# A change to a kernel

A Trainium2 kernel in Tile for eight cores. Each change is traced through the code before it is run; then its result is given, and at the end why.

## The inputs

From the reference program:

~~~python
kernel_name = 'mk_adj_preln_d2_adj_512_86c548'
def setup_float32(seed: int = 0):
    np.random.seed(seed)
    _w = jnp.asarray
    def _rec_inputs():
        import jax
        import jax.numpy as jnp
        _gk = jax.random.key(0)
        x = -0.0003929 + 0.9999 * jax.random.normal(jax.random.fold_in(_gk, 1), (32, 512, 512), jnp.float32)
        _w = (1.0 + jnp.arange(512, dtype=jnp.float32)) ** -0.5
        _w = _w / _w.mean()
        _pij = jnp.clip(0.0078125 * _w[:, None] * _w[None, :], 0.0, 1.0)
        _a = jax.random.uniform(jax.random.fold_in(_gk, 2), (512, 512)) < _pij
        _a = jnp.logical_or(_a, jnp.eye(512, dtype=bool))
        _af = _a.astype(jnp.float32)
        _af = _af * jax.random.uniform(jax.random.fold_in(_gk, 3), (512, 512), jnp.float32, 0.05, 1)
        adj = _af
        return x, adj
    x, adj = _rec_inputs()
    def _L0_gnn_setup():
        import jax, jax.numpy as jnp
        import numpy as np
        B, N, D, O = (8, 4096, 512, 512)
        key = jax.random.key(0)
        k1, k2, k3, k4 = jax.random.split(key, 4)
        x = jax.random.normal(k1, (B, N, D), dtype=jnp.float32)
        adj = jax.random.uniform(k2, (N, N), dtype=jnp.float32)
        weight = jax.random.normal(k3, (D, O), dtype=jnp.float32) * 0.02
        bias = jax.random.normal(k4, (O,), dtype=jnp.float32) * 0.02
        return {'x': x, 'adj': adj, 'weight': weight, 'bias': bias}
    _L0_gnn_all = _L0_gnn_setup()
    _L0_gnn_in = {k: v for k, v in _L0_gnn_all.items() if k in ('weight', 'bias', )}
    del _L0_gnn_all
    def _L1_gnn_setup():
        import jax, jax.numpy as jnp
        import numpy as np
        B, N, D, H = (4, 2048, 512, 8)
        HD = D // H
        key = jax.random.key(0)
        ks = jax.random.split(key, 10)
        x = jax.random.normal(ks[0], (B, N, D), dtype=jnp.float32)
        adj = (jax.random.uniform(ks[1], (N, N)) < 0.1).astype(jnp.float32)
        s = 1.0 / np.sqrt(D)
        Wq = jax.random.normal(ks[2], (D, D), dtype=jnp.float32) * s
        Wk = jax.random.normal(ks[3], (D, D), dtype=jnp.float32) * s
        Wv = jax.random.normal(ks[4], (D, D), dtype=jnp.float32) * s
        Wo = jax.random.normal(ks[5], (D, D), dtype=jnp.float32) * s
        bq = jnp.zeros((D,), jnp.float32)
        bk = jnp.zeros((D,), jnp.float32)
        bv = jnp.zeros((D,), jnp.float32)
        bo = jnp.zeros((D,), jnp.float32)
        return {'x': x, 'adj': adj, 'Wq': Wq, 'bq': bq, 'Wk': Wk, 'bk': bk, 'Wv': Wv, 'bv': bv, 'Wo': Wo, 'bo': bo}
    _L1_gnn_all = _L1_gnn_setup()
    _L1_gnn_in = {k: v for k, v in _L1_gnn_all.items() if k in ('Wq', 'bq', 'Wk', 'bk', 'Wv', 'bv', 'Wo', 'bo', )}
    del _L1_gnn_all
    return {
        "x": x,
        "adj": adj,
        "L0_gnn_weight": _L0_gnn_in["weight"],
        "L0_gnn_bias": _L0_gnn_in["bias"],
        "L1_gnn_Wq": _L1_gnn_in["Wq"],
        "L1_gnn_bq": _L1_gnn_in["bq"],
        "L1_gnn_Wk": _L1_gnn_in["Wk"],
        "L1_gnn_bk": _L1_gnn_in["bk"],
        "L1_gnn_Wv": _L1_gnn_in["Wv"],
        "L1_gnn_bv": _L1_gnn_in["bv"],
        "L1_gnn_Wo": _L1_gnn_in["Wo"],
        "L1_gnn_bo": _L1_gnn_in["bo"],
    }
def setup_inputs():
    return {k: jnp.asarray(v).astype(jnp.bfloat16) for k, v in setup_float32(0).items()}
~~~

## The kernel

This version passes the check below. Parts that the changes do not touch are left out, as marked.

~~~python
from concourse import bass, mybir
from concourse.masks import make_identity
from concourse.kernels.custom_comms.mesh import tile_mesh_allgather_device
from concourse.libnrt import PhysicalAddress, get_dma_mask_from_physical, logical_to_physical_core_id
FP32 = mybir.dt.float32
BF16 = mybir.dt.bfloat16
ACT = mybir.ActivationFunctionType
ALU = mybir.AluOpType
AX = mybir.AxisListType
P = 128
T = 4
N = 512
H = 8
HD = 64
NB = 4
EPS = 1e-5
LIMIT = 1e15
def input_shard_spec():
    return {"x": (("core_a", "core_b", "hbm"), None, None)}
def kernel(tc, ins, outs):
    from contextlib import ExitStack
    nc = tc.nc
    x, adj, out = ins["x"], ins["adj"], outs[0]
    with ExitStack() as stack:
        pool = lambda name, bufs, **k: stack.enter_context(tc.tile_pool(name=name, bufs=bufs, **k))
        const = pool("const", 1)
        one = pool("one", 1)
        work = pool("work", 2)
        small = pool("small", 3)
        ppool = pool("pp", 12)
        xpool = pool("xx", 3)
        psS = stack.enter_context(tc.psum_pool(name="psS", bufs=2))
        psM = stack.enter_context(tc.psum_pool(name="psM", bufs=3))
        psO = stack.enter_context(tc.psum_pool(name="psO", bufs=1))
        xs = [const.tile([P, T, N], BF16, name=f"xt{b}") for b in range(NB)]
        x_v = [x[b, :, :].rearrange("(t p) d -> p t d", p=P) for b in range(NB)]
        adj_n = const.tile([P, T, N], BF16, name="adj_n")
        adj_v = adj[:, :].rearrange("(t p) m -> p t m", p=P)
        W = {}
        def load_w(k, eng):
            w = const.tile([P, T, N], BF16, name="w_" + k)
            eng.dma_start(out=w[:], in_=ins[k][:, :].rearrange("(t p) o -> p t o", p=P))
            W[k] = w
        x_tile = lambda t, eng: eng.dma_start(out=xs[0][:, t, :], in_=x_v[0][:, t, :])
        x_tile(0, nc.sync)
        x_tile(2, nc.scalar)
        x_tile(1, nc.sync)
        x_tile(3, nc.scalar)
        nc.sync.dma_start(out=adj_n[:, 0:2, :], in_=adj_v[:, 0:2, :])
        nc.scalar.dma_start(out=adj_n[:, 2:4, :], in_=adj_v[:, 2:4, :])
        b0 = const.tile([P, N], BF16, name="b0")
        load_w("L0_gnn_weight", nc.sync)
        nc.scalar.dma_start(out=b0[:], in_=ins["L0_gnn_bias"][:].partition_broadcast(P))
        load_w("L1_gnn_Wq", nc.sync)
        load_w("L1_gnn_Wk", nc.sync)
        load_w("L1_gnn_Wv", nc.sync)
        nc.sync.dma_start(out=xs[1][:], in_=x_v[1])
        load_w("L1_gnn_Wo", nc.sync)
        bo = const.tile([P, N], BF16, name="bo")
        nc.sync.dma_start(out=bo[:], in_=ins["L1_gnn_bo"][:].partition_broadcast(P))
        nc.sync.dma_start(out=xs[2][:], in_=x_v[2])
        nc.sync.dma_start(out=xs[3][:], in_=x_v[3])
        pid = nc.sync.partition_id()
        ident = const.tile([P, P], BF16, name="ident")
        make_identity(nc, ident[:])
        halves = const.tile([P, T], FP32, name="halves")
        nc.gpsimd.memset(halves[:], -0.5)
        bcol = const.tile([P, 3, T], BF16, name="bcol")
        for i, k in enumerate(("L1_gnn_bq", "L1_gnn_bk", "L1_gnn_bv")):
            nc.gpsimd.dma_start(out=bcol[:, i, :], in_=ins[k][:].rearrange("(t p) -> p t", p=P))
        bcf = const.tile([P, 3, T], FP32, name="bcf")
        chk = const.tile([P, NB, 48], FP32, name="chk")
        zeros = const.tile([P, N], BF16, name="zeros")
        nc.vector.memset(zeros[:], 0.0)
        ones = const.tile([1, P], BF16, name="ones")
        nc.vector.memset(ones[:], 1.0)
        ones_sq = const.tile([P, P], BF16, name="ones_sq")
        nc.gpsimd.memset(ones_sq[:], 1.0)
        now = [0.0]
        pend = []
        seq = [0]
        def at(dt, fn):
            seq[0] += 1
            pend.append((now[0] + dt, seq[0], fn))
        def adv(dt):
            end = now[0] + dt
            while True:
                due = [e for e in pend if e[0] <= end]
                if not due:
                    break
                e = min(due, key=lambda e: e[:2])
                pend.remove(e)
                now[0] = max(now[0], e[0])
                e[2]()
            now[0] = end
        done = set()
        def need(*keys):
            for k in keys:
                while k not in done:
                    adv(0.1)
        def flush():
            while pend:
                adv(1.0)
        adjT = const.tile([P, T, N], BF16, name="adjT")
        ET = const.tile([P, T, N], BF16, name="ET")
        bo2 = const.tile([P, N], FP32, name="bo2")
        vaug = []
        for i in range(2):
            v = const.tile([P, T, H, HD + 1], BF16, name=f"vaug{i}")
            nc.gpsimd.memset(v[:, :, :, HD : HD + 1], 1.0)
            vaug.append(v)
        def transpose4(dst, src, evac):
            ps = psM.tile([P, T, P], BF16, name="mm")
            for c in range(T):
                nc.tensor.transpose(ps[:, c, :], src[:, c * P : (c + 1) * P], ident[:])
            adv(0.3)
            evac(dst, ps[:])
        def group(lhs, rhs, evac, i):
            ps = psM.tile([P, N], FP32, name="mm")
            for c in range(T):
                nc.tensor.matmul(ps[:], lhs(c, i), rhs(c), start=c == 0, stop=c == T - 1)
            adv(1.06)
            evac(i, ps)
        e_n = one.tile([P, T, N], BF16, name="e_n")
        m_n = xpool.tile([P, T, N], FP32, name="x2")
        nmxs = {}
        def mask_rows(t):
            amax = small.tile([P, 1], FP32, name="amax")
            nc.vector.tensor_reduce(out=amax[:], in_=adj_n[:, t, :], axis=AX.X, op=ALU.max)
            nc.vector.tensor_scalar(m_n[:, t, :], adj_n[:, t, :], -1.0, 1e9, ALU.add, ALU.mult)
            nmxs[t] = small.tile([P, 1], FP32, name="nmx", bufs=4)
            nc.vector.tensor_scalar(nmxs[t][:], amax[:], -1.0, -1e9, ALU.add, ALU.mult)
        def mask_exp(t):
            nc.scalar.activation(e_n[:, t, :], m_n[:, t, :], ACT.Exp, bias=nmxs[t][:])
        def mask_T(t):
            ps = (psM if t else psO).tile([P, T, P], BF16, name="mm" if t else "O")
            for c in range(T):
                nc.tensor.transpose(ps[:, c, :], e_n[:, t, c * P : (c + 1) * P], ident[:])
            adv(0.3)
            nc.vector.tensor_copy(ET[:, :, t * P : (t + 1) * P], ps[:])
        bvb = const.tile([P, T, P], BF16, name="bvb")
        def make_bo2():
            group(
                lambda c, i: bvb[:, c, :],
                lambda c: W["L1_gnn_Wo"][:, c, :],
                lambda i, ps: nc.vector.tensor_tensor(bo2[:], ps[:], bo[:], ALU.add),
                0,
            )
        def ln_pair(srcs):
            st = small.tile([P, 2, 6], FP32, name="st2", bufs=4)
            mv = small.tile([P, 2, 2], FP32, name="mv2", bufs=4)
            ve = small.tile([P, 2], FP32, name="ve2", bufs=4)
            rs = small.tile([P, 2], FP32, name="rs2", bufs=4)
            for j in range(2):
                nc.vector.bn_stats(st[:, j, :], srcs[j])
            for j in range(2):
                nc.vector.bn_aggr(mv[:, j, :], st[:, j, :])
            nc.vector.tensor_scalar(ve[:], mv[:, :, 1], EPS, None, ALU.add)
            nc.gpsimd.tensor_tensor(rs[:], ve[:], halves[:, 0:2], ALU.pow)
            return mv, rs
        hs, xbs, yTs, hns, hTs, qs, ks, ys, oTs = ({} for _ in range(9))
        def tile_of(d, b, name, pool=None):
            if b not in d:
                d[b] = (pool or one).tile([P, T, N], BF16, name=name)
            return d[b]
        def ln1(b, t):
            xt = xs[b]
            h = tile_of(hs, b, "h", work)
            mv, rs = ln_pair([xt[:, t + j, :] for j in range(2)])
            nm = small.tile([P, 2], FP32, name="nm2", bufs=4)
            def mid():
                nc.vector.scalar_tensor_tensor(nm[:], mv[:, :, 0], -1.0, rs[:], ALU.mult, ALU.mult)
            def fin(j):
                nc.scalar.activation(h[:, t + j, :], xt[:, t + j, :], ACT.Relu, scale=rs[:, j : j + 1], bias=nm[:, j : j + 1])
                done.add(("h", b, t + j))
            at(2.6, mid)
            at(3.6, lambda: fin(0))
            at(4.8, lambda: fin(1))
        def add_b0(b, t):
            if t == 0:
                xbs[b] = xpool.tile([P, T, N], FP32, name="x2")
            nc.gpsimd.tensor_tensor(xbs[b][:, t, :], xs[b][:, t, :], b0[:], ALU.add)
        def add_bo2(b, t):
            nc.gpsimd.tensor_tensor(xbs[b][:, t, :], xbs[b][:, t, :], bo2[:], ALU.add)
        def yT_(b, i):
            yT = tile_of(yTs, b, "yT")
            need(*(("h", b, t) for t in range(T)))
            h = hs[b]
            group(lambda c, i: h[:, c, i * P : (i + 1) * P], lambda c: adjT[:, c, :], lambda i, ps: nc.scalar.copy(yT[:, i, :], ps[:]), i)
        def L0_(b, i):
            hn = tile_of(hns, b, "hn")
            xb, yT = xbs[b], yTs[b]
            def evac(i, ps):
                nc.vector.tensor_tensor(xb[:, i, :], ps[:], xb[:, i, :], ALU.add)
                if i % 2 == 0:
                    return
                mv, rs = ln_pair([xb[:, i - 1, :], xb[:, i, :]])
                def fin(j):
                    nc.vector.tensor_scalar(hn[:, i - 1 + j, :], xb[:, i - 1 + j, :], mv[:, j, 0:1], rs[:, j : j + 1], ALU.subtract, ALU.mult)
                    done.add(("hn", b, i - 1 + j))
                at(2.6, lambda: fin(0))
                at(2.7, lambda: fin(1))
            group(lambda c, i: yT[:, c, i * P : (i + 1) * P], lambda c: W["L0_gnn_weight"][:, c, :], evac, i)
        def hT_(b, t):
            need(("hn", b, t))
            hT = tile_of(hTs, b, "hT")
            transpose4(hT[:, :, t * P : (t + 1) * P], hns[b][:, t, :], lambda d, s: nc.scalar.activation(d, s, ACT.Relu))
        def qk_(b, i, j, on_dve):
            z = tile_of((qs, ks)[j], b, "qT" if j == 0 else "kT", work)
            w = W["L1_gnn_Wq" if j == 0 else "L1_gnn_Wk"]
            hT = hTs[b]
            def evac(i, ps):
                if on_dve:
                    nc.vector.tensor_scalar(z[:, i, :], ps[:], bcf[:, j, i : i + 1], None, ALU.add)
                else:
                    nc.scalar.activation(z[:, i, :], ps[:], ACT.Identity, bias=bcf[:, j, i : i + 1])
            group(lambda c, i: w[:, c, i * P : (i + 1) * P], lambda c: hT[:, c, :], evac, i)
        def q_(b, i):
            qk_(b, i, 0, False)
        def k_(b, i):
            qk_(b, i, 1, False)
        def v_(b, i):
            v, hT = vaug[b % 2], hTs[b]
            group(
                lambda c, i: hT[:, c, i * P : (i + 1) * P],
                lambda c: W["L1_gnn_Wv"][:, c, :],
                lambda i, ps: nc.vector.tensor_copy(v[:, i, :, 0:HD], ps[:].rearrange("p (h d) -> p h d", h=H)),
                i,
            )
        def scores(b, s):
# ... lines 231 to 233 left out
            for kt in (2 * kt2, 2 * kt2 + 1):
                ps = psS.tile([P, 2, N], FP32, name="S")
# ... lines 236 to 240 left out
            for n, (kt, ps) in enumerate(tiles):
                pe = work.tile([P, 2, N], BF16, name="pe", bufs=3)
                j = 4 * hp + kt
                nc.scalar.activation(pe[:], ps[:], ACT.Exp, scale=0.125, accum_out=chk[:, b, j : j + 1])
                pt = ppool.tile([P, 2, N], BF16, name="pt")
                pts.setdefault((b, hp), []).append(pt)
                def mult(pe=pe, pt=pt, kt=kt):
                    nc.vector.tensor_tensor(pt[:], pe[:], ET[:, kt, :].unsqueeze(1).to_broadcast([P, 2, N]), ALU.mult)
                    done.add(("p", b, hp, kt))
                at(1.2 + 0.95 * n, mult)
        def av(b, hd):
            need(*(("p", b, hd // 2, kt) for kt in range(T)))
            v, on, pt = vaug[b % 2], ons[b], pts[b, hd // 2]
            po = psO.tile([P, T, HD + 1], FP32, name="O")
            for qt in range(T):
                for kt in range(T):
                    nc.tensor.matmul(po[:, qt, :], pt[kt][:, hd % 2, qt * P : (qt + 1) * P], v[:, kt, hd, :], start=kt == 0, stop=kt == T - 1)
            adv(0.7)
            ri = chk[:, b, 16 + 4 * hd : 20 + 4 * hd].unsqueeze(2)
            nc.vector.reciprocal(ri, po[:, :, HD : HD + 1])
            nc.vector.tensor_tensor(on[:, :, hd, :], po[:, :, 0:HD], ri.to_broadcast([P, T, HD]), ALU.mult)
        def av_half(b, hp, qh):
            need(*(("p", b, hp, kt, qh) for kt in range(T)))
            v, on, pt = vaug[b % 2], ons[b], pts[b, hp, qh]
            po = psO.tile([P, 2, 2, HD + 1], FP32, name="O")
# ... lines 266 to 281 left out
        def scores_half(b, hp, qh):
            qT, kT = qs[b], ks[b]
            sets = []
            Q = N // 2
            for kt2 in range(2):
                ps = psS.tile([P, 2, 2, Q], FP32, name="S")
# ... lines 288 to 294 left out
            for n, (kt2, ps) in enumerate(sets):
                pe = work.tile([P, 2, 2, Q], BF16, name="pe", bufs=3)
                j = 4 * hp + 2 * qh + kt2
                nc.scalar.activation(pe[:], ps[:], ACT.Exp, scale=0.125, accum_out=chk[:, b, j : j + 1])
                pt = ppool.tile([P, 2, 2, Q], BF16, name="pt")
                pts.setdefault((b, hp, qh), []).append(pt)
                def mult(pe=pe, pt=pt, kt2=kt2):
                    nc.vector.tensor_tensor(
                        pt[:], pe[:], ET[:, 2 * kt2 : 2 * kt2 + 2, qh * Q : (qh + 1) * Q].unsqueeze(1).to_broadcast([P, 2, 2, Q]), ALU.mult
                    )
                    for kt in (2 * kt2, 2 * kt2 + 1):
                        done.add(("p", b, hp, kt, qh))
                at(1.2 + 0.95 * n, mult)
        def oT_(b, t):
            oT = tile_of(oTs, b, "oT")
            transpose4(oT[:, :, t * P : (t + 1) * P], ons[b][:, t, :, :].rearrange("p h d -> p (h d)"), nc.vector.tensor_copy if t % 2 else nc.scalar.copy)
        def Wo_(b, i):
            y = tile_of(ys, b, "y", work)
            oT, xb = oTs[b], xbs[b]
            group(
                lambda c, i: oT[:, c, i * P : (i + 1) * P],
                lambda c: W["L1_gnn_Wo"][:, c, :],
                lambda i, ps: nc.vector.tensor_tensor(y[:, i, :], ps[:], xb[:, i, :], ALU.add),
                i,
            )
        pieces = [(b, t, t + 2) for b in range(NB - 2) for t in (0, 2)] + [(b, t, t + 1) for b in (NB - 2, NB - 1) for t in range(T)]
        every = {(b, t0): nc.dram_tensor(f"every{b}_{t0}", [8, t1 - t0, P, N], BF16) for b, t0, t1 in pieces}
        phys_of = [[logical_to_physical_core_id(r, k, trn_type="TRN2") for r in range(128)] for k in range(2)]
        def send(b, t0, t1):
# ... lines 324 to 326 left out
            for arm in tc.SwitchCoreId([E.Pool], n=256):
# ... lines 328 to 340 left out
                else:
                    cc.wait_entry_barrier(synchronizes=[])
                    total = 0
                    for k in range(1, 8):
                        total += bin(get_dma_mask_from_physical(phys_of[arm.node_id_4 & 1][arm.logical + k], target)).count("1")
                    cc.wait_inc(sem, total, acquire=[dst[:, :, :, :]])
            outv = out[:, :, :].rearrange("(r b) (t p) d -> b r t p d", b=NB, p=P)[b]
            nc.sync.dma_start(out=outv[0, t0:t1, :, :].rearrange("t p d -> p t d"), in_=y[:, t0:t1, :], cond=pid == 0)
            return dst, outv
        def store(b, t0, t1, sent):
            dst, outv = sent
            n = t1 - t0
            nc.sync.dma_start(
                out=outv[1:8, t0:t1, :, :].rearrange("r t p d -> r (t p d)"),
                in_=dst[1:8, :, :, :].rearrange("r t p d -> r (t p d)"),
                cond=pid == 0,
            )
        E = mybir.EngineType
# ... lines 359 to 362 left out
        flag_mine = const.tile([P, 1], FP32, name="flag_mine")
        flag_all = const.tile([P, 8, 1], FP32, name="flag_all")
        flag = const.tile([P, 1], mybir.dt.int32, name="flag")
# ... lines 366 to 373 left out
        def ship(b, t0, t1):
            sent = send(b, t0, t1)
            store(b, t0, t1, sent)
        def S_(b, i):
            scores(b, i)
        def av_(b, hd):
            av(b, hd)
        def ln1_(b, i):
            ln1(b, i)
        def x0_(b, i):
            add_b0(b, i)
        def x2_(b, i):
            add_bo2(b, i)
        def ship_(b, i):
            at(0.8, lambda: ship(b, i, i + 2))
        def bo2_(b, i):
            if b == 0:
                make_bo2()
        def check_(b, i):
            ok = small.tile([P, NB * 48], BF16, name="ok", bufs=1)
            nc.vector.tensor_scalar(ok[:], chk[:].rearrange("p b k -> p (b k)"), LIMIT, None, ALU.is_le)
            row = small.tile([P, 1], BF16, name="okrow", bufs=1)
            nc.vector.tensor_reduce(out=row[:], in_=ok[:], axis=AX.X, op=ALU.min)
            ps = psM.tile([P, 1], FP32, name="mm")
            nc.tensor.matmul(ps[:], ones_sq[:], row[:], start=True, stop=True)
            def fin():
                nc.vector.tensor_scalar(flag_mine[:], ps[:], P - 0.5, None, ALU.is_lt)
                cc.remote_dma_broadcast_einops(flag_all[:], flag_mine[:], remote_sem=cc.sems[-1], repeat="R p f -> S p R f")
                cc.wait_inc(cc.sems[-1], 16, acquire=[flag_all[:]])
            at(0.3, fin)
        def window(b, plan):
            for f, d, i in plan:
                if 0 <= b + d < NB:
                    f(b + d, i)
        PLAN = (
# ... lines 409 to 417 left out
        def hS(b, i):
            scores_half(b, i % T, i // T)
        def avA(b, hp):
            av_half(b, hp, 0)
        def avB(b, hp):
            av_half(b, hp, 1)
        def tail_(b, i):
            at(0.8, lambda: ship(b, i, i + 1))
        def warm_(b, i):
            dummy(i)
        LAST = (
            b_(v_, 3) + b_(hS, 0) + b_(q_, 1) + p_(oT_, 0) + b_(k_, 1) + p_(oT_, 1) + p_(Wo_, 0) + p_(tail_, 0)
            + b_(hS, 1) + b_(q_, 2) + p_(oT_, 2) + b_(k_, 2) + p_(Wo_, 1) + p_(tail_, 1) + p_(oT_, 3)
            + b_(hS, 2) + b_(q_, 3) + b_(k_, 3) + p_(Wo_, 2) + p_(tail_, 2) + b_(avA, 0)
# ... lines 432 to 438 left out
        def dummy(n):
            ps = psM.tile([P, N], FP32, name="mm")
            for _ in range(n):
                nc.tensor.matmul(ps[:], zeros[:, 0:P], zeros[:], start=True, stop=True)
        def startup():
            h = tile_of(hs, 0, "h", work)
            yT = tile_of(yTs, 0, "yT")
            hn = tile_of(hns, 0, "hn")
            x2 = xbs[0] = xpool.tile([P, T, N], FP32, name="x2")
            def chain(src, relu):
                st = [small.tile([P, 6], FP32, name="st", bufs=8) for _ in range(T)]
                mv = [small.tile([P, 2], FP32, name="mv", bufs=8) for _ in range(T)]
                ve = [small.tile([P, 1], FP32, name="ve", bufs=8) for _ in range(T)]
                rs = [small.tile([P, 1], FP32, name="rs", bufs=8) for _ in range(T)]
                nm = [small.tile([P, 1], FP32, name="nm", bufs=8) for _ in range(T)]
                for t in range(T + 2):
                    if t < T:
                        nc.vector.bn_stats(st[t][:], src(t))
                        nc.vector.bn_aggr(mv[t][:], st[t][:])
                        nc.vector.tensor_scalar(ve[t][:], mv[t][:, 1:2], EPS, None, ALU.add)
                        nc.gpsimd.tensor_tensor(rs[t][:], ve[t][:], halves[:, 0:1], ALU.pow)
                    u = t - 1
                    if 0 <= u < T:
                        nc.vector.scalar_tensor_tensor(nm[u][:], mv[u][:, 0:1], -1.0, rs[u][:], ALU.mult, ALU.mult)
                        relu(u, rs[u][:], nm[u][:])
            def adj_T(t, copy):
                ps = psM.tile([P, T, P], BF16, name="mm")
                for c in range(T):
                    nc.tensor.transpose(ps[:, c, :], adj_n[:, t, c * P : (c + 1) * P], ident[:])
                copy(adjT[:, :, t * P : (t + 1) * P], ps[:])
            def relu_h(t, rs, nm):
                nc.scalar.activation(h[:, t, :], xs[0][:, t, :], ACT.Relu, scale=rs, bias=nm)
                if t == 0:
                    for u in range(3):
                        adj_T(u, nc.scalar.copy)
            dummy(8)
            chain(lambda t: xs[0][:, t, :], relu_h)
            adj_T(3, nc.vector.tensor_copy)
            l0 = [psM.tile([P, N], FP32, name="mm")[:] for _ in range(3)]
            def residual(i):
                nc.tensor.matmul(l0[i], ident[:], xs[0][:, i, :], start=True, stop=False)
                nc.tensor.matmul(l0[i], ones[:], b0[0:1, :], start=False, stop=False)
            for i in range(3):
                residual(i)
            for t in range(T):
                mask_rows(t)
            for t in range(T):
                mask_exp(t)
            pss = [psS.tile([P, 2, N], FP32, name="S") for _ in range(2)]
            for c in range(T):
                for i in range(T):
                    nc.tensor.matmul(pss[i // 2][:, i % 2, :], h[:, c, i * P : (i + 1) * P], adjT[:, c, :], start=c == 0, stop=c == T - 1)
            for i in range(T):
                (nc.vector.tensor_copy if i % 2 else nc.scalar.copy)(yT[:, i, :], pss[i // 2][:, i % 2, :])
            nc.vector.tensor_copy(bcf[:], bcol[:])
            nc.vector.tensor_copy(bvb[:], bcol[:, 2, :].unsqueeze(2).to_broadcast([P, T, P]))
            l0.append(psS.tile([P, 2, N], FP32, name="S")[:, 0, :])
            residual(3)
            rsn = []
            for t in range(T + 1):
                if t < T:
                    for c in range(T):
                        nc.tensor.matmul(l0[t], yT[:, c, t * P : (t + 1) * P], W["L0_gnn_weight"][:, c, :], start=False, stop=c == T - 1)
                    nc.scalar.copy(x2[:, t, :], l0[t])
                    st = small.tile([P, 6], FP32, name="st", bufs=8)
                    mv = small.tile([P, 2], FP32, name="mv", bufs=8)
                    ve = small.tile([P, 1], FP32, name="ve", bufs=8)
                    rs = small.tile([P, 1], FP32, name="rs", bufs=8)
                    nc.vector.bn_stats(st[:], l0[t])
                    nc.vector.bn_aggr(mv[:], st[:])
                    nc.vector.tensor_scalar(ve[:], mv[:, 1:2], EPS, None, ALU.add)
                    nc.gpsimd.tensor_tensor(rs[:], ve[:], halves[:, 0:1], ALU.pow)
                    rsn.append((mv, rs))
                if t:
                    mv, rs = rsn[t - 1]
                    nc.vector.tensor_scalar(hn[:, t - 1, :], l0[t - 1], mv[:, 0:1], rs[:], ALU.subtract, ALU.mult)
                    done.add(("hn", 0, t - 1))
            for t in range(T):
                mask_T(t)
                hT_(0, t)
                if t:
                    v_(0, t - 1)
                if t == 2:
                    ln1(1, 0)
            q_(0, 0)
            k_(0, 0)
            ln1(1, 2)
        with tc.manual_schedule(engines={E.PE, E.DVE, E.Activation, E.Pool}):
            startup()
            for b in range(NB):
                ons[b] = work.tile([P, T, H, HD], BF16, name="on")
                plan = list(PLAN if b < NB - 1 else LAST)
                window(b, plan)
            flush()
            nc.vector.tensor_reduce(out=flag[:], in_=flag_all[:].rearrange("p r f -> p (r f)"), axis=AX.X, op=ALU.max)
        cc_stack.close()
        def exact():
            msk = xpool.tile([P, T, N], FP32, name="x2")
            for t in range(T):
                nc.vector.tensor_scalar(msk[:, t, :], adj_n[:, t, :], -1.0, 1e9, ALU.add, ALU.mult)
            mine = nc.dram_tensor("exact_mine", [NB, T, P, N], BF16)
            full = nc.dram_tensor("exact_full", [8, NB, T, P, N], BF16)
            xt = xs[0]
            def gemm(lhs, rhs, evac):
                for i in range(T):
                    ps = psM.tile([P, N], FP32, name="mm")
                    for c in range(T):
                        nc.tensor.matmul(ps[:], lhs(c, i), rhs(c), start=c == 0, stop=c == T - 1)
                    evac(i, ps)
            def ln(dst, src):
                st = small.tile([P, 6], FP32, name="st", bufs=8)
                mv = small.tile([P, 2], FP32, name="mv", bufs=8)
                ve = small.tile([P, 1], FP32, name="ve", bufs=8)
                rs = small.tile([P, 1], FP32, name="rs", bufs=8)
                nc.vector.bn_stats(st[:], src)
                nc.vector.bn_aggr(mv[:], st[:])
                nc.vector.tensor_scalar(ve[:], mv[:, 1:2], EPS, None, ALU.add)
                nc.gpsimd.tensor_tensor(rs[:], ve[:], halves[:, 0:1], ALU.pow)
                nc.vector.tensor_scalar(dst, src, mv[:, 0:1], rs[:], ALU.subtract, ALU.mult)
                nc.vector.tensor_scalar(dst, dst, 0.0, None, ALU.max)
            with tc.For_i(0, NB, 1) as b:
                nc.sync.dma_start(out=xt[:], in_=x[bass.ds(b, 1), :, :].rearrange("o (t p) d -> p (o t) d", p=P))
                h = work.tile([P, T, N], BF16, name="h")
                yT = one.tile([P, T, N], BF16, name="yT")
                hn = one.tile([P, T, N], BF16, name="hn")
                hT = one.tile([P, T, N], BF16, name="hT")
                oT = one.tile([P, T, N], BF16, name="oT")
                qT = work.tile([P, T, N], BF16, name="qT")
                kT = work.tile([P, T, N], BF16, name="kT")
                y = work.tile([P, T, N], BF16, name="y")
                on = work.tile([P, T, H, HD], BF16, name="on")
                x2 = xpool.tile([P, T, N], FP32, name="x2")
                v = vaug[0]
                for t in range(T):
                    ln(h[:, t, :], xt[:, t, :])
                gemm(
                    lambda c, i: h[:, c, i * P : (i + 1) * P],
                    lambda c: adjT[:, c, :],
                    lambda i, ps: nc.scalar.copy(yT[:, i, :], ps[:]),
                )
                def x2_evac(i, ps):
                    nc.vector.tensor_tensor(x2[:, i, :], ps[:], xt[:, i, :], ALU.add)
                    nc.vector.tensor_tensor(x2[:, i, :], x2[:, i, :], b0[:], ALU.add)
                    ln(hn[:, i, :], x2[:, i, :])
                gemm(lambda c, i: yT[:, c, i * P : (i + 1) * P], lambda c: W["L0_gnn_weight"][:, c, :], x2_evac)
                for t in range(T):
                    ps = psM.tile([P, T, P], BF16, name="mm")
                    for c in range(T):
                        nc.tensor.transpose(ps[:, c, :], hn[:, t, c * P : (c + 1) * P], ident[:])
                    nc.scalar.copy(hT[:, :, t * P : (t + 1) * P], ps[:])
                for j, (z, k) in enumerate(((qT, "L1_gnn_Wq"), (kT, "L1_gnn_Wk"))):
                    gemm(
                        lambda c, i: W[k][:, c, i * P : (i + 1) * P],
                        lambda c: hT[:, c, :],
                        lambda i, ps: nc.scalar.activation(z[:, i, :], ps[:], ACT.Identity, bias=bcf[:, j, i : i + 1]),
                    )
                gemm(
                    lambda c, i: hT[:, c, i * P : (i + 1) * P],
                    lambda c: W["L1_gnn_Wv"][:, c, :],
                    lambda i, ps: nc.vector.tensor_copy(v[:, i, :, 0:HD], ps[:].rearrange("p (h d) -> p h d", h=H)),
                )
                for hd in range(H):
                    sl = slice((hd % 2) * HD, (hd % 2 + 1) * HD)
                    for t in range(T):
                        s = psS.tile([P, 2, N], FP32, name="S")
                        nc.tensor.matmul(
                            s[:, 0, :], qT[sl, hd // 2, t * P : (t + 1) * P], kT[sl, hd // 2, :], start=True, stop=True, tile_position=((hd % 2) * HD, 0)
                        )
                        sm = work.tile([P, N], FP32, name="sm")
                        nc.vector.scalar_tensor_tensor(sm[:], s[:, 0, :], 0.125, msk[:, t, :], ALU.mult, ALU.add)
                        nmx = small.tile([P, 1], FP32, name="nmx", bufs=4)
                        nc.vector.tensor_reduce(out=nmx[:], in_=sm[:], axis=AX.X, op=ALU.max)
                        nc.vector.tensor_scalar(nmx[:], nmx[:], -1.0, None, ALU.mult)
                        pe = work.tile([P, 2, N], BF16, name="pe", bufs=3)
                        rsum = small.tile([P, 1], FP32, name="rs", bufs=8)
                        nc.scalar.activation(pe[:, 0, :], sm[:], ACT.Exp, bias=nmx[:], accum_out=rsum[:])
                        nc.vector.reciprocal(rsum[:], rsum[:])
                        ps = psM.tile([P, T, P], BF16, name="mm")
                        for c in range(T):
                            nc.tensor.transpose(ps[:, c, :], pe[:, 0, c * P : (c + 1) * P], ident[:])
                        nc.vector.tensor_copy(pe[:, 1, :], ps[:].rearrange("p c q -> p (c q)"))
                        po = psO.tile([P, HD], FP32, name="O")
                        for c in range(T):
                            nc.tensor.matmul(po[:], pe[:, 1, c * P : (c + 1) * P], v[:, c, hd, 0:HD], start=c == 0, stop=c == T - 1)
                        nc.vector.tensor_scalar(on[:, t, hd, :], po[:], rsum[:], None, ALU.mult)
                for t in range(T):
                    ps = psM.tile([P, T, P], BF16, name="mm")
                    for c in range(T):
                        nc.tensor.transpose(ps[:, c, :], on[:, t, 2 * c : 2 * c + 2, :].rearrange("p h d -> p (h d)"), ident[:])
                    nc.scalar.copy(oT[:, :, t * P : (t + 1) * P], ps[:])
                def y_evac(i, ps):
                    nc.vector.tensor_tensor(x2[:, i, :], ps[:], x2[:, i, :], ALU.add)
                    nc.vector.tensor_tensor(y[:, i, :], x2[:, i, :], bo2[:], ALU.add)
                gemm(lambda c, i: oT[:, c, i * P : (i + 1) * P], lambda c: W["L1_gnn_Wo"][:, c, :], y_evac)
                nc.sync.dma_start(out=mine[bass.ds(b, 1), :, :, :].rearrange("o t p d -> p (o t) d"), in_=y[:])
            tile_mesh_allgather_device(
                tc,
                full[:, :, :, :, :].rearrange("r b t p d -> (r b t p d)"),
                mine[:, :, :, :].rearrange("b t p d -> (b t p d)"),
                replica_groups=[list(range(8))],
            )
            nc.sync.dma_start(
                out=out[:, :, :].rearrange("(r b) n d -> r (b n d)", b=NB), in_=full[:, :, :, :, :].rearrange("r b t p d -> r (b t p d)"), cond=pid == 0
            )
# ... lines 643 to 646 left out
~~~

## The check

Each version is built for the chip and then run in the instruction-level simulator with its race detector on. The run must end, and the outputs must be finite and agree with the reference within bounds. A version can fail by a data race, a semaphore race, a deadlock, NaN or inf, wrong values, a read of memory that it has not written, or a refusal by the build. The simulator fills memory that was never written with NaN and refuses most reads of bytes that still belong to an earlier tile. Tile gives a tile its slot at its first write; tiles of one tag take their slots in the order in which the code first writes them, while other ready work may be reordered; a deadlock over slots is found when the kernel is built. The race detector takes semaphore waits and drains, with what follows from them, as order. Queue order serves between TensorE's matmuls and transposes, except in the row-tile case below; on another engine it does not order a compute instruction's write after an earlier compute instruction's read, whatever the distance. It also counts as data races, when nothing orders them, two engines on one PSUM bank and 32-partition quadrant, reads included; two matmuls from different row tiles of one tiling mode into one bank and quadrant; and two Pool instructions in which different Q7 cores both read or both write the same 16 partitions, the cores being counted from each operand's start partition. A wait on an engine's compute instruction covers its earlier compute instructions. Most reads of SBUF or PSUM bytes last written under another tensor's name are refused, padding included.

## Change 1, to the kernel above

~~~diff
--- before.py
+++ after.py
@@ -51,10 +51,10 @@
         b0 = const.tile([P, N], BF16, name="b0")
         load_w("L0_gnn_weight", nc.sync)
         nc.scalar.dma_start(out=b0[:], in_=ins["L0_gnn_bias"][:].partition_broadcast(P))
+        nc.sync.dma_start(out=xs[1][:], in_=x_v[1])
+        load_w("L1_gnn_Wv", nc.sync)
         load_w("L1_gnn_Wq", nc.sync)
         load_w("L1_gnn_Wk", nc.sync)
-        load_w("L1_gnn_Wv", nc.sync)
-        nc.sync.dma_start(out=xs[1][:], in_=x_v[1])
         load_w("L1_gnn_Wo", nc.sync)
         bo = const.tile([P, N], BF16, name="bo")
         nc.sync.dma_start(out=bo[:], in_=ins["L1_gnn_bo"][:].partition_broadcast(P))
@@ -66,8 +66,6 @@
         halves = const.tile([P, T], FP32, name="halves")
         nc.gpsimd.memset(halves[:], -0.5)
         bcol = const.tile([P, 3, T], BF16, name="bcol")
-        for i, k in enumerate(("L1_gnn_bq", "L1_gnn_bk", "L1_gnn_bv")):
-            nc.gpsimd.dma_start(out=bcol[:, i, :], in_=ins[k][:].rearrange("(t p) -> p t", p=P))
         bcf = const.tile([P, 3, T], FP32, name="bcf")
         chk = const.tile([P, NB, 48], FP32, name="chk")
         zeros = const.tile([P, N], BF16, name="zeros")
@@ -75,7 +73,6 @@
         ones = const.tile([1, P], BF16, name="ones")
         nc.vector.memset(ones[:], 1.0)
         ones_sq = const.tile([P, P], BF16, name="ones_sq")
-        nc.gpsimd.memset(ones_sq[:], 1.0)
         now = [0.0]
         pend = []
         seq = [0]
@@ -107,7 +104,6 @@
         vaug = []
         for i in range(2):
             v = const.tile([P, T, H, HD + 1], BF16, name=f"vaug{i}")
-            nc.gpsimd.memset(v[:, :, :, HD : HD + 1], 1.0)
             vaug.append(v)
         def transpose4(dst, src, evac):
             ps = psM.tile([P, T, P], BF16, name="mm")
@@ -184,7 +180,7 @@
             nc.gpsimd.tensor_tensor(xbs[b][:, t, :], xbs[b][:, t, :], bo2[:], ALU.add)
         def yT_(b, i):
             yT = tile_of(yTs, b, "yT")
-            need(*(("h", b, t) for t in range(T)))
+            need(*(("h", b, t) for t in range(T if b > 1 else 0)))
             h = hs[b]
             group(lambda c, i: h[:, c, i * P : (i + 1) * P], lambda c: adjT[:, c, :], lambda i, ps: nc.scalar.copy(yT[:, i, :], ps[:]), i)
         def L0_(b, i):
@@ -441,93 +437,180 @@
             for _ in range(n):
                 nc.tensor.matmul(ps[:], zeros[:, 0:P], zeros[:], start=True, stop=True)
         def startup():
-            h = tile_of(hs, 0, "h", work)
-            yT = tile_of(yTs, 0, "yT")
+            h = [tile_of(hs, b, "h", work) for b in range(2)]
+            yT0 = tile_of(yTs, 0, "yT")
             hn = tile_of(hns, 0, "hn")
             x2 = xbs[0] = xpool.tile([P, T, N], FP32, name="x2")
-            def chain(src, relu):
-                st = [small.tile([P, 6], FP32, name="st", bufs=8) for _ in range(T)]
-                mv = [small.tile([P, 2], FP32, name="mv", bufs=8) for _ in range(T)]
-                ve = [small.tile([P, 1], FP32, name="ve", bufs=8) for _ in range(T)]
-                rs = [small.tile([P, 1], FP32, name="rs", bufs=8) for _ in range(T)]
-                nm = [small.tile([P, 1], FP32, name="nm", bufs=8) for _ in range(T)]
-                for t in range(T + 2):
-                    if t < T:
-                        nc.vector.bn_stats(st[t][:], src(t))
-                        nc.vector.bn_aggr(mv[t][:], st[t][:])
-                        nc.vector.tensor_scalar(ve[t][:], mv[t][:, 1:2], EPS, None, ALU.add)
-                        nc.gpsimd.tensor_tensor(rs[t][:], ve[t][:], halves[:, 0:1], ALU.pow)
-                    u = t - 1
-                    if 0 <= u < T:
-                        nc.vector.scalar_tensor_tensor(nm[u][:], mv[u][:, 0:1], -1.0, rs[u][:], ALU.mult, ALU.mult)
-                        relu(u, rs[u][:], nm[u][:])
-            def adj_T(t, copy):
+            tiny = lambda name, n=1: [small.tile([P, n], FP32, name=name, bufs=12) for _ in range(T)]
+            class Chain:
+                def __init__(self, src):
+                    self.src = src
+                    self.st, self.mv, self.ve, self.rs, self.nm = tiny("st", 6), tiny("mv", 2), tiny("ve"), tiny("rs"), tiny("nm")
+                def stats(self, t):
+                    nc.vector.bn_stats(self.st[t][:], self.src(t))
+                def var(self, t):
+                    nc.vector.bn_aggr(self.mv[t][:], self.st[t][:])
+                def eps(self, t):
+                    nc.vector.tensor_scalar(self.ve[t][:], self.mv[t][:, 1:2], EPS, None, ALU.add)
+                    nc.gpsimd.tensor_tensor(self.rs[t][:], self.ve[t][:], halves[:, 0:1], ALU.pow)
+                def shift(self, t):
+                    nc.vector.scalar_tensor_tensor(self.nm[t][:], self.mv[t][:, 0:1], -1.0, self.rs[t][:], ALU.mult, ALU.mult)
+                def relu(self, t, dst):
+                    nc.scalar.activation(dst, self.src(t), ACT.Relu, scale=self.rs[t][:], bias=self.nm[t][:])
+            def adj_T(t):
                 ps = psM.tile([P, T, P], BF16, name="mm")
                 for c in range(T):
                     nc.tensor.transpose(ps[:, c, :], adj_n[:, t, c * P : (c + 1) * P], ident[:])
-                copy(adjT[:, :, t * P : (t + 1) * P], ps[:])
-            def relu_h(t, rs, nm):
-                nc.scalar.activation(h[:, t, :], xs[0][:, t, :], ACT.Relu, scale=rs, bias=nm)
-                if t == 0:
-                    for u in range(3):
-                        adj_T(u, nc.scalar.copy)
-            dummy(8)
-            chain(lambda t: xs[0][:, t, :], relu_h)
-            adj_T(3, nc.vector.tensor_copy)
+                return lambda: nc.vector.tensor_copy(adjT[:, :, t * P : (t + 1) * P], ps[:])
+            first = Chain(lambda t: xs[0][:, t, :])
+            second = Chain(lambda t: xs[1][:, t, :])
+            third = Chain(lambda t: l0[t])
+            dummy(9)
+            ev = [adj_T(0), adj_T(1)]
+            dummy(1)
+            first.stats(0)
+            first.stats(2)
+            first.var(0)
+            first.eps(0)
+            first.stats(1)
+            first.var(2)
+            first.eps(2)
+            first.shift(0)
+            first.relu(0, h[0][:, 0, :])
+            first.stats(3)
+            first.var(1)
+            first.eps(1)
+            ev[0]()
+            first.var(3)
+            first.eps(3)
+            first.shift(2)
+            first.relu(2, h[0][:, 2, :])
+            ev[1]()
+            ev = [adj_T(2), adj_T(3)]
+            first.shift(1)
+            first.relu(1, h[0][:, 1, :])
+            ev[0]()
+            first.shift(3)
+            first.relu(3, h[0][:, 3, :])
+            ev[1]()
+            dummy(2)
+            for i, k in enumerate(("L1_gnn_bq", "L1_gnn_bk", "L1_gnn_bv")):
+                nc.gpsimd.dma_start(out=bcol[:, i, :], in_=ins[k][:].rearrange("(t p) -> p t", p=P))
+            nc.gpsimd.memset(ones_sq[:], 1.0)
+            for i in range(2):
+                nc.gpsimd.memset(vaug[i][:, :, :, HD : HD + 1], 1.0)
+            pss = [psS.tile([P, 2, N], FP32, name="S") for _ in range(2)]
+            for c in (0, 2, 1, 3):
+                for i in range(T):
+                    nc.tensor.matmul(pss[i // 2][:, i % 2, :], h[0][:, c, i * P : (i + 1) * P], adjT[:, c, :], start=c == 0, stop=c == 3)
+            for t in (0, 1):
+                mask_rows(t)
+                mask_exp(t)
             l0 = [psM.tile([P, N], FP32, name="mm")[:] for _ in range(3)]
             def residual(i):
                 nc.tensor.matmul(l0[i], ident[:], xs[0][:, i, :], start=True, stop=False)
                 nc.tensor.matmul(l0[i], ones[:], b0[0:1, :], start=False, stop=False)
             for i in range(3):
                 residual(i)
-            for t in range(T):
-                mask_rows(t)
-            for t in range(T):
-                mask_exp(t)
-            pss = [psS.tile([P, 2, N], FP32, name="S") for _ in range(2)]
+            second.stats(0)
+            second.stats(1)
+            for i in range(T):
+                (nc.vector.tensor_copy if i % 2 else nc.scalar.copy)(yT0[:, i, :], pss[i // 2][:, i % 2, :])
+            second.var(0)
+            second.var(1)
+            second.eps(0)
+            second.eps(1)
+            second.stats(2)
+            second.shift(0)
+            second.shift(1)
+            second.stats(3)
+            for t in (0, 1):
+                second.relu(t, h[1][:, t, :])
+            second.var(2)
+            second.var(3)
+            second.eps(2)
+            second.eps(3)
+            sA = psS.tile([P, 2, N], FP32, name="S")
+            sB = psS.tile([P, 2, N], FP32, name="S")
+            l0.append(sA[:, 0, :])
+            L0_mm = lambda t, c: nc.tensor.matmul(l0[t], yT0[:, c, t * P : (t + 1) * P], W["L0_gnn_weight"][:, c, :], start=False, stop=c == T - 1)
             for c in range(T):
-                for i in range(T):
-                    nc.tensor.matmul(pss[i // 2][:, i % 2, :], h[:, c, i * P : (i + 1) * P], adjT[:, c, :], start=c == 0, stop=c == T - 1)
-            for i in range(T):
-                (nc.vector.tensor_copy if i % 2 else nc.scalar.copy)(yT[:, i, :], pss[i // 2][:, i % 2, :])
+                L0_mm(0, c)
+                L0_mm(1, c)
+            mask_rows(2)
+            second.shift(2)
+            second.shift(3)
+            for t in (2, 3):
+                second.relu(t, h[1][:, t, :])
+            for c in range(T):
+                L0_mm(2, c)
+            residual(3)
+            for c in range(T):
+                L0_mm(3, c)
+            nc.scalar.copy(x2[:, 0, :], l0[0])
+            nc.scalar.copy(x2[:, 1, :], l0[1])
+            third.stats(0)
+            third.stats(1)
+            third.var(0)
+            third.eps(0)
+            third.var(1)
+            third.eps(1)
+            third.stats(2)
+            third.var(2)
+            third.eps(2)
+            third.shift(0)
+            third.relu(0, hn[:, 0, :])
+            third.shift(1)
+            third.relu(1, hn[:, 1, :])
+            third.stats(3)
+            third.var(3)
+            third.eps(3)
+            third.shift(2)
+            third.relu(2, hn[:, 2, :])
+            nc.vector.tensor_copy(x2[:, 2, :], l0[2])
+            third.shift(3)
+            third.relu(3, hn[:, 3, :])
+            nc.vector.tensor_copy(x2[:, 3, :], l0[3])
+            hT = tile_of(hTs, 0, "hT")
+            def yT1_mm(i, dst):
+                for c in range(T):
+                    nc.tensor.matmul(dst, h[1][:, c, i * P : (i + 1) * P], adjT[:, c, :], start=c == 0, stop=c == T - 1)
+            def hT_0(t):
+                ps = psM.tile([P, T, P], BF16, name="mm")
+                for c in range(T):
+                    nc.tensor.transpose(ps[:, c, :], hn[:, t, c * P : (c + 1) * P], ident[:])
+                nc.vector.tensor_copy(hT[:, :, t * P : (t + 1) * P], ps[:])
+            yT1_mm(0, sB[:, 0, :])
+            yT1_mm(1, sB[:, 1, :])
+            mask_T(0)
+            mask_exp(2)
+            hT_0(0)
+            yT1_mm(2, sA[:, 1, :])
+            hT_0(1)
+            hT_0(2)
+            yT1 = tile_of(yTs, 1, "yT")
+            nc.scalar.copy(yT1[:, 0, :], sB[:, 0, :])
+            nc.scalar.copy(yT1[:, 1, :], sB[:, 1, :])
+            nc.scalar.copy(yT1[:, 2, :], sA[:, 1, :])
+            v_(0, 0)
+            hT_0(3)
+            mask_rows(3)
+            mask_exp(3)
             nc.vector.tensor_copy(bcf[:], bcol[:])
             nc.vector.tensor_copy(bvb[:], bcol[:, 2, :].unsqueeze(2).to_broadcast([P, T, P]))
-            l0.append(psS.tile([P, 2, N], FP32, name="S")[:, 0, :])
-            residual(3)
-            rsn = []
-            for t in range(T + 1):
-                if t < T:
-                    for c in range(T):
-                        nc.tensor.matmul(l0[t], yT[:, c, t * P : (t + 1) * P], W["L0_gnn_weight"][:, c, :], start=False, stop=c == T - 1)
-                    nc.scalar.copy(x2[:, t, :], l0[t])
-                    st = small.tile([P, 6], FP32, name="st", bufs=8)
-                    mv = small.tile([P, 2], FP32, name="mv", bufs=8)
-                    ve = small.tile([P, 1], FP32, name="ve", bufs=8)
-                    rs = small.tile([P, 1], FP32, name="rs", bufs=8)
-                    nc.vector.bn_stats(st[:], l0[t])
-                    nc.vector.bn_aggr(mv[:], st[:])
-                    nc.vector.tensor_scalar(ve[:], mv[:, 1:2], EPS, None, ALU.add)
-                    nc.gpsimd.tensor_tensor(rs[:], ve[:], halves[:, 0:1], ALU.pow)
-                    rsn.append((mv, rs))
-                if t:
-                    mv, rs = rsn[t - 1]
-                    nc.vector.tensor_scalar(hn[:, t - 1, :], l0[t - 1], mv[:, 0:1], rs[:], ALU.subtract, ALU.mult)
-                    done.add(("hn", 0, t - 1))
-            for t in range(T):
-                mask_T(t)
-                hT_(0, t)
-                if t:
-                    v_(0, t - 1)
-                if t == 2:
-                    ln1(1, 0)
+            mask_T(1)
             q_(0, 0)
+            mask_T(2)
             k_(0, 0)
-            ln1(1, 2)
+            v_(0, 1)
+            mask_T(3)
+            v_(0, 2)
+            yT_(1, 3)
         with tc.manual_schedule(engines={E.PE, E.DVE, E.Activation, E.Pool}):
             startup()
             for b in range(NB):
                 ons[b] = work.tile([P, T, H, HD], BF16, name="on")
-                plan = list(PLAN if b < NB - 1 else LAST)
+                plan = [e for e in (PLAN if b < NB - 1 else LAST) if b or e[0] is not yT_]
                 window(b, plan)
             flush()
             nc.vector.tensor_reduce(out=flag[:], in_=flag_all[:].rearrange("p r f -> p (r f)"), axis=AX.X, op=ALU.max)
~~~

### Trace

1. The diff, in order.
- Sync loads: `xs[1]` and `L1_gnn_Wv` now precede Wq and Wk.
- The `bcol` DMAs, the `ones_sq` memset and the `vaug` ones-column memsets leave the preamble and reappear inside `startup`.
- `yT_`: `need` is empty for b <= 1.
- `startup` is rewritten. It uses `Chain`, small tags `st, mv, ve, rs, nm` at bufs=12, psM tag "mm", psS tag "S" (`pss`, `sA`, `sB`), psO tag "O", `yT0`/`yT1`, and `hT` for batch 0. `ln1(1, .)` is gone.
- The window plan for b=0 drops the `yT_` entries.

2. Load order. Each destination is its own const tile with one writer. Readers include the `second` chain (`xs[1]`), `v_` (Wv), `q_` and `k_`. Only arrival time changes, and Tile derives the waits from the tile accesses.

3. Moved initialisations: is anything read before its write?
- `bcol` is read by `nc.vector.tensor_copy(bcf[:], bcol[:])` and the `bvb` copy. Both are written after the loop of three `nc.gpsimd.dma_start`, which fills i = 0, 1, 2, the whole tile.
- `bcf` is read first by `q_(0, 0)`, after its copy.
- `bvb` is read by `make_bo2`, called in a window.
- `ones_sq` is read in `check_`, a plan function.
- `vaug[i][..., HD]` is read by `av`. `v_` writes only columns 0:HD, so the 65th column comes from the memset, and both tiles get it.
Every reader comes later in code than its writer.

4. psM has three slots for "mm"; call them A, B, C.
- `dummy(9)` takes A, `adj_T(0)` B, `adj_T(1)` C, `dummy(1)` A again.
- If `adj_T(2)` takes B, its last reader is `ev[0]()`; if `adj_T(3)` takes C, it is read by `ev[1]()`. Both evacuations are issued above `ev = [adj_T(2), adj_T(3)]`.
- `dummy(2)`, `l0[0]`, `l0[1]` and `l0[2]` are behind the second pair of `ev` calls.
- No further "mm" tile is written until `hT_0(0)`; by then `third.relu(0)` and the copy to `x2[:, 0, :]` have been issued. `hT_0(1)` and `hT_0(2)` stand behind the readers of `l0[1]` and `l0[2]`, `nc.vector.tensor_copy(x2[:, 2, :], l0[2])` included.
- After that come `v_(0, 0)`, `hT_0(3)`, `mask_T(1)`, `q_`, `mask_T(2)`, `k_`, `v_`, `mask_T(3)`, `v_`, `yT_(1, 3)`, each evacuated inside its own call.
No tile waits for a reader issued below it.

5. psS has two slots of two banks.
- `pss[0]` and `pss[1]` fill both. Their readers are the four `yT0` copies.
- `sA` is first written by `residual(3)`, and `sB` by `yT1_mm(0, ...)`; both lie below those copies.
- `l0[3]` is `sA[:, 0, :]`, one 2 KiB bank; `yT1_mm(2, sA[:, 1, :])` uses the other. Does its `start=True` clear bits of `l0[3]`? The Trainium skill's page on PSUM says that a first matmul clears bits only over the bank holding its output. `l0[3]` had also been finished and read by then.
- Both tiles are released after the three `nc.scalar.copy(yT1[...])`, ahead of any `scores`.
PSUM is 3 + 4 + 1 = 8 banks, unchanged.

6. Accumulation groups.
- `pss` runs c in (0, 2, 1, 3) with `start=c == 0, stop=c == 3`. Those are the first and last trips, and each i has its own bank.
- `l0[i]` starts with `residual(i)`, adds `b0`, then `L0_mm` with `start=False`. For i = 0 and 1 these interleave, but in separate slots.
- `sB[:, 0, :]` and `sB[:, 1, :]` are separate banks and groups.

7. Chains: is each input present?
- For `first`, t = 0: stats, var, eps with its Pool pow, shift, relu. t = 2, 1, 3 run likewise.
- For `second`, `shift(2)` and `shift(3)` follow `eps(2)` and `eps(3)`; the relus follow the shifts.
- For `third`, t = 3 gets stats, var, eps, then `shift(3)`, then `relu(3, ...)`. Its lambda resolves `l0` when called, when it holds four entries.
- Each tag gets 4 tiles × 3 chains = 12 at bufs=12, so nothing is recycled in startup. Growth is small: 4 extra slots of tiny tiles in five tags.
The `exact` path still asks bufs=8 for `st`, `mv`, `ve` and `rs`. How the builder treats differing bufs for one tag is not shown, so no verdict rests on it.

8. Values. Formerly `hn` was normalised and the evacuation of `hT_` applied Relu. Now `third.relu` forms relu(rs·x − mean·rs) into `hn`, and `hT_0` is a plain copy. Relu commutes with transposition, so `hT` holds the same quantity. `x2` still gets un-normalised `l0[t]` for all four t. DVE and ACT both read `l0` banks; Tile's same-bank tracking puts a wait between two engines there. The PSUM reads carry one PSUM tensor input each, and no Pool instruction has a PSUM operand.

9. One-buffer tiles in `one`.
- `yT`: `yT1` shares the slot of `yT0`. Its first write, `nc.scalar.copy(yT1[:, 0, :], sB[:, 0, :])`, comes after `L0_mm(3, c)` in code, the last read of `yT0`, and the WAR wait is Tile's.
- Chunks 0, 1, 2 come from the three scalar copies and chunk 3 from `yT_(1, 3)`, so `yTs[1]` is complete for `L0_(1, i)`.
- `hn` and `hT` of batch 1 are first written in a window.
- `h` has two work slots, for batches 0 and 1. Batch 2 takes the slot of batch 0, whose `pss` reads are behind it.
- xpool: `m_n` is written first by `mask_rows(0)`, then `x2`, the same order as before.

10. Keys: could `need` spin for ever?
- `("h", 1, t)` is never added now, but `yT_` for b=1 asks for `range(0)`, and the printed code has no other asker.
- `("hn", 0, t)` was asked by `hT_(0, t)`, now replaced by `hT_0`.
- For b = 2 and 3, `ln1` still adds the `h` keys through the plan.
- PLAN's entries are left out. The filter drops `yT_` only in window 0. Startup has already issued all four chunks of batch 1.
With `need` empty, data order rests on Tile: `second.relu(0..3)` wrote `h[1]` earlier in code.

11. Masks. `mask_rows(t)` precedes `mask_exp(t)` for each t, and `mask_exp(t)` precedes `mask_T(t)`; t = 2 straddles `mask_T(0)` harmlessly. The `nmx` tag has 4 slots for 4 tiles. `mask_T(0)` uses psO, before any `av`. `ET` is complete, column blocks 0 to 3, before any score `mult`.

12. Pool instructions added near each other: the pows, memsets and DMA issues all start at partition 0, so one core serves the same 16 partitions in each. `rs[t]` is a separate tile per t, and its DVE or ACT readers get semaphore waits from Tile.

13. Weighing. No fault was found; every dependency points backward in code on every engine, so no slot cycle forms. The riskiest new access is the write of `yT1` over the single `yT` slot, closed by `L0_mm(3, c)` standing above it with Tile's wait. The remaining doubt is the bufs mismatch with `exact` and the unseen PLAN. The forecast is that the version passes.

Verdict before the run: it passes the check (chance of passing: 82 in 100).

### Result

The version was refused by the build.

~~~text
AssertionError: In a pool, same tags must have the same bufs, align_bytes and offset, but bufs 8 != 12 or align_bytes 32 != 32 or offset None != None for st
~~~

## Trying a fix

Step 7 saw this mismatch and left it open. In the message, 12 is the count that `tiny` asks for `st`, and 8 is `ln`'s in `exact`. `mv`, `ve` and `rs` clash likewise, `rsum` included. One count per tag is needed; 8 in `tiny` mends all four together.

~~~diff
--- before.py
+++ after.py
@@ -442,5 +442,5 @@
             hn = tile_of(hns, 0, "hn")
             x2 = xbs[0] = xpool.tile([P, T, N], FP32, name="x2")
-            tiny = lambda name, n=1: [small.tile([P, n], FP32, name=name, bufs=12) for _ in range(T)]
+            tiny = lambda name, n=1: [small.tile([P, n], FP32, name=name, bufs=8) for _ in range(T)]
             class Chain:
                 def __init__(self, src):
~~~

Every printed use of the four tags now asks for 8. The new risk is reuse: `first` and `second` fill the eight slots, so `third` must recycle those of `first`. All readers of `first`, its four relus included, stand above `third.stats(0)`, so the waits point backward and no slot cycle forms. Space does not grow. What remains is a fault that the refusal hid, in the left-out plan or the rewritten startup. Chance of passing: 86 in 100.

The patched version passed the check.

The run confirms that with one count per tag the version builds, and that its reuse of slots in `startup` raises no deadlock or race in the simulator; it was not run on a chip. The patch cures the fault for the check. It gives up the 12 slots that the change asked for: tiles of `third` now wait for slots that `first` used. No other printed place needs mending.

## Why change 1 failed

The rule is that all tiles of one tag in one pool must be requested with the same bufs, since they share one set of slots; the message holds align_bytes and offset to the same rule. A tile's tag defaults to its name, so requests in different functions meet in one tag. Before the change, `chain`, the loop over `rsn`, `ln` and `rsum` all said `bufs=8`, and that kept the counts equal.

On a chip. The build refuses this version, so no program exists and nothing reaches a chip.

The trace in hindsight. Step 7 met the fault and dropped it. It noted that "The `exact` path still asks bufs=8 for `st`, `mv`, `ve` and `rs`", then closed with "no verdict rests on it". What the builder would do was treated as unknown, although a conflicting declaration is the kind of thing a build refuses. The printed code pointed the same way: the other tags with an explicit bufs that are requested in more than one printed place, `nmx` at 4 and `pe` at 3, repeat one number at each request. Step 7 also left out `rsum`, a further request of `rs` at 8. Step 13 then said that no fault was found while listing this same mismatch as a doubt, and gave 82. Step 12's claim about the moved Pool work was not tested by this result, since the build stopped; the patched version, which has the same Pool work, passed the check. Its 8 slots also show that the 12 of step 7, with which "nothing is recycled in startup", were not needed for correctness.

To carry over. When a change alters the bufs, align_bytes or offset of a tile, search the whole kernel, untouched fallback paths included, for every request of its tag (here its name) in the same pool and require one value of each: the build refuses a mismatch.
